# A change to a kernel

A Trainium2 kernel in raw Bass. Each change is traced through the code before it is run; then its result is given, and at the end why.

## The inputs

From the reference program:

~~~python
kernel_name = 'mk_adaln_d1_jaxref_r2_3463e7'
_drawn_inputs = setup_inputs
def setup_inputs(seed: int=0):
    np.random.seed(seed)
    _w = jnp.asarray
    def _L0_attn_setup():
        import jax, jax.numpy as jnp
        import numpy as np
        D_MODEL = 512
        N_HEAD = 16
        SEG = 128
        HEAD_DIM = D_MODEL // N_HEAD
        SCALE = 1.0 / HEAD_DIM ** 0.5
        key = jax.random.key(seed)
        ks = jax.random.split(key, 9)
        B, L, D = (4, 2048, D_MODEL)
        s = 1.0 / np.sqrt(D)
        x = jax.random.normal(ks[0], (B, L, D), dtype=jnp.float32)
        Wq = jax.random.uniform(ks[1], (D, D), jnp.float32, -s, s)
        bq = jax.random.uniform(ks[2], (D,), jnp.float32, -s, s)
        Wk = jax.random.uniform(ks[3], (D, D), jnp.float32, -s, s)
        bk = jax.random.uniform(ks[4], (D,), jnp.float32, -s, s)
        Wv = jax.random.uniform(ks[5], (D, D), jnp.float32, -s, s)
        bv = jax.random.uniform(ks[6], (D,), jnp.float32, -s, s)
        Wo = jax.random.uniform(ks[7], (D, D), jnp.float32, -s, s)
        bo = jax.random.uniform(ks[8], (D,), jnp.float32, -s, s)
        return {'x': x, 'Wq': Wq, 'bq': bq, 'Wk': Wk, 'bk': bk, 'Wv': Wv, 'bv': bv, 'Wo': Wo, 'bo': bo}
    _L0_attn_in = _L0_attn_setup()
    def _L0_ffn_setup():
        import jax, jax.numpy as jnp
        import numpy as np
        B, S, D, H, E = (8, 1024, 512, 2048, 16)
        key = jax.random.key(seed)
        ks = jax.random.split(key, 4)
        sd = 1.0 / np.sqrt(D).astype(np.float32)
        sh = 1.0 / np.sqrt(H).astype(np.float32)
        return {'x': jax.random.normal(ks[0], (B, S, D), jnp.float32), 'Wg': jax.random.normal(ks[1], (D, E), jnp.float32) * sd, 'bg': jnp.zeros((E,), jnp.float32), 'W1': jax.random.normal(ks[2], (E, D, H), jnp.float32) * sd, 'b1': jnp.zeros((E, H), jnp.float32), 'W2': jax.random.normal(ks[3], (E, H, D), jnp.float32) * sh, 'b2': jnp.zeros((E, D), jnp.float32)}
    _L0_ffn_in = _L0_ffn_setup()
    _L0_c = _w((lambda *s: np.random.randn(*s).astype(np.float32) * 0.05)(4, 512))
    _L0_wmod = _w((lambda *s: np.random.randn(*s).astype(np.float32) * 0.05)(512, 6 * 512) * 512 ** (-0.5))
    _d = {'L0_attn_x': _L0_attn_in['x'], 'L0_attn_Wq': _L0_attn_in['Wq'], 'L0_attn_bq': _L0_attn_in['bq'], 'L0_attn_Wk': _L0_attn_in['Wk'], 'L0_attn_bk': _L0_attn_in['bk'], 'L0_attn_Wv': _L0_attn_in['Wv'], 'L0_attn_bv': _L0_attn_in['bv'], 'L0_attn_Wo': _L0_attn_in['Wo'], 'L0_attn_bo': _L0_attn_in['bo'], 'L0_ffn_Wg': _L0_ffn_in['Wg'], 'L0_ffn_bg': _L0_ffn_in['bg'], 'L0_ffn_W1': _L0_ffn_in['W1'], 'L0_ffn_b1': _L0_ffn_in['b1'], 'L0_ffn_W2': _L0_ffn_in['W2'], 'L0_ffn_b2': _L0_ffn_in['b2'], 'L0_c': _L0_c, 'L0_wmod': _L0_wmod}
    _x0 = _d['L0_attn_x']
    _d['L0_attn_x'] = jax.random.normal(jax.random.fold_in(jax.random.key(seed), 1), (4, 2048, 512), dtype=_x0.dtype)
    del _x0
    return _d
def setup_inputs(seed=0):
    import zlib
    import numpy as np
    out = dict(_drawn_inputs(seed))
    spreads = {'L0_ffn_bg': (0.0, 0.466), 'L0_ffn_b1': (0.0, 0.8), 'L0_ffn_b2': (0.0, 0.8)}
    factors = {'L0_attn_bq': 25.503, 'L0_attn_bk': 64.0, 'L0_attn_bv': 6.748, 'L0_attn_bo': 7.74}
    for name, (base, spread) in spreads.items():
        noise = np.random.default_rng([zlib.crc32(name.encode()), seed]).standard_normal(out[name].shape)
        drawn = base * np.exp(spread * noise) if base else spread * noise
        out[name] = jnp.asarray(drawn.astype(out[name].dtype))
    for name, factor in factors.items():
        out[name] = (out[name] * factor).astype(out[name].dtype)
    return out
~~~

## The kernel

This version passes the check below. Parts that the changes do not touch are left out, as marked.

~~~python
from contextlib import ExitStack
import concourse.bass as bass
from concourse import mybir
F32 = mybir.dt.float32
F32R = mybir.dt.float32r
BF16 = mybir.dt.bfloat16
I32 = mybir.dt.int32
ACT = mybir.ActivationFunctionType
ALU = mybir.AluOpType
AX_X = mybir.AxisListType.X
P = 128
GS = 4
# ... lines 13 to 20 left out
SA, CA, GA, SB, CB, GB, VC = range(7)
class Group:
    def __init__(self, half, par):
        self.half, self.par, self.n = half, par, half * 2 + par
    def plus(self, k):
        q = self.par + k
        return Group(self.half + q // 2, q % 2)
def build_block(nc, x, wq, bq, wk, bk, wv, bv, wo, bo, wg, bg, w1, b1, w2, b2, cond, wmod, out):
    NBATCH, L, D = x.shape
    T = NBATCH * L
    KC = D // P
    NG = T // ROWS
    GPB = L // ROWS
    NSEG = T // P
    E = wg.shape[1]
    H = w1.shape[2]
# ... lines 37 to 39 left out
    HC = HB // P
# ... lines 41 to 48 left out
    KB = 1024
# ... lines 50 to 68 left out
    def over(start, *tensors):
        made = []
        for name, shape, dt in tensors:
            t, start = at(name, shape, dt, start)
            made.append(t)
        return made
    ident = keep("ident", [P, P], F32)
# ... lines 76 to 79 left out
    QUAD = P // KC
    wg_s = keep("wg_s", [P, KC, QUAD], F32)
    b1_col = keep("b1_col", [P, E * H // P], F32)
# ... lines 83 to 85 left out
    mod_col = keep("mod_col", [P, 2, KC, NBATCH], F32)
# ... lines 87 to 99 left out
     VE2, MN2, RS2, NR2, QC, QCS, QRAW) = (per_tok[:, i, :] for i in range(24))
    stats = [keep(f"stats{i}", [P, GS, 6], F32) for i in range(2)]
    mv = [keep(f"mv{i}", [P, GS, 2], F32) for i in range(2)]
# ... lines 103 to 109 left out
    bv_pad = keep("bv_pad", [P, KC, QUAD], F32)
    quad_sum = keep("quad_sum", [P, NSEG], F32)
# ... lines 112 to 115 left out
    r_m, r_v, r_xa, r_ht, r_split, r_xr = (region(16) for _ in range(6))
    r_gt, r_u, r_h2, r_h2t, r_p = region(8), region(16), region(16), region(8), region(6)
    r_tab, r_raw0 = region(32), region(8)
    full = [P, KC, D]
    m_hi, m_lo = over(r_m, ("m_hi", full, F32R), ("m_lo", full, F32R))
    v_hi, v_lo = over(r_v, ("v_hi", full, F32R), ("v_lo", full, F32R))
    xa = over(r_xa, ("xa0", full, F32), ("xa1", full, F32))
    ht = over(r_ht, ("ht0", full, F32), ("ht1", full, F32))
    ht_hi, ht_lo = over(r_split, ("ht_hi", full, F32R), ("ht_lo", full, F32R))
    xr = over(r_xr, ("xr0", full, F32), ("xr1", full, F32))
    gt, = over(r_gt, ("gt", full, F32))
    u_hi, u_lo = over(r_u, ("u_hi", full, F32R), ("u_lo", full, F32R))
    h2 = over(r_h2, ("h2_0", full, F32), ("h2_1", full, F32))
    h2t, = over(r_h2t, ("h2t", full, F32))
    seg_sq = [P, GS, P]
    prob, pt_hi, pt_lo = over(r_p, ("prob", seg_sq, F32), ("pt_hi", seg_sq, F32R), ("pt_lo", seg_sq, F32R))
    logit_parts, qc_junk = over(cursor[0], ("logit_parts", [P, ROWS], F32), ("qc_junk", [P, D], F32))
    batch_rows = [P, NBATCH, D]
    ga_tab, cb_tab, sb_tab, vc_tab = over(r_tab, *((f"{k}_tab", batch_rows, F32) for k in ("ga", "cb", "sb", "vc")))
    wq_s, wk_s = over(r_xr, ("wq_s", full, F32), ("wk_s", full, F32))
# ... lines 136 to 142 stand in the diff
    wm_s = [wm_a, wm_b, wm_d, wm_c, wm_b, wm_a]
    modr, sc_rows = over(r_h2, ("modr", [NBATCH, 7, D], F32), ("sc_rows", [NBATCH, D], F32))
    g_x, g_a, g_b = over(r_p, ("g_x", [NSEG, D], F32), ("g_a", [NSEG, D], F32), ("g_b", [NSEG, D], F32))
    b1_rows, bo_row, bqk, hg_t = over(r_tab, ("b1_rows", [P, 2, P], F32), ("bo_row", [1, D], F32),
                                      ("bqk", [NBATCH, 2, D], F32), ("hg_t", [P, KC, NSEG], F32))
    g_split, brow, u_row, gg_t = over(r_tab + 8 * KB, ("g_split", [NSEG, 3, D], BF16), ("brow", [P, D], F32),
                                      ("u_row", [1, D], F32), ("gg_t", [P, KC, NSEG], F32))
    sg, pg, pg_t, table_init, sc_tmp, bias_rows, g_c, m_f3 = over(
        r_tab + 16 * KB, ("sg", [NSEG, NSEG], F32), ("pg", [NSEG, P], F32),
        ("pg_t", [NSEG, NSEG], F32), ("table_init", [P, E * CAP // P, 2], I32),
        ("sc_tmp", [NBATCH, D], F32), ("bias_rows", [3 * KC, P], F32),
        ("g_c", [NSEG, D], F32), ("m_f3", [P, D], F32))
    m_f.append(m_f3)
# ... lines 156 to 176 left out
    banks = [stack.enter_context(nc.psum_tensor(f"bank{i}", [P, 512], F32)) for i in range(8)]
    big, (t1_last, pt_bank, lg_bank, pos_bank) = banks[:4], banks[4:]
    s_bank = big[3]
    y_bank, h_bank = banks[:4], banks[4:]
    def sem(name):
        return stack.enter_context(nc.semaphore(name))
    made = sem("made")
    ident_made = sem("ident_made")
    init_made = sem("init_made")
    wg_cleared = sem("wg_cleared")
    cond_in, bias_in, wv_in, wo_in, summ_in = (sem(f"{k}_in") for k in ("cond", "bias", "wv", "wo", "summ"))
    wqk_in = [sem(f"wqk_in{k}") for k in range(KC)]
    wm_in = [sem(f"wm_in{i}") for i in range(6)]
# ... lines 190 to 196 stand in the diff
    vcg_in, qcg_in = sem("vcg_in"), sem("qcg_in")
    tab_in, qc_in, late_tab_in = sem("tab_in"), sem("qc_in"), sem("late_tab_in")
    gsum_stats, gsum_rstd, gsum_xn, gsum_step = (sem(f"gsum_{k}") for k in ("stats", "rstd", "xn", "step"))
    gsum_masked, gsum_negb, gsum_exp, gsum_prob = (sem(f"gsum_{k}") for k in ("masked", "negb", "exp", "prob"))
    g_split_done, g_stored, table_cleared = sem("g_split_done"), sem("g_stored"), sem("table_cleared")
# ... lines 202 to 239 left out
    def wait_past(eng, s, n):
        if not isinstance(n, int) or n > 0:
            eng.wait_ge(s, n)
    def stand_alone(eng, passed):
        eng.sem_inc(passed, 1)
    def chunk(k):
        return slice(k * P, (k + 1) * P)
# ... lines 247 to 249 left out
        return rows[bass.ds(g.n * ROWS, ROWS), :].rearrange("(s p) d -> p s d", p=P)
    def t1_bank(g, k):
        return t1_last if k == KC - 1 and not (isinstance(g.n, int) and g.n == 0) else big[k]
    def split3(pe, o, a_hi, a_lo, b_hi, b_lo, start, stop):
# ... lines 254 to 267 stand in the diff
            wait_past(eng, g2_done, (NB - 1) * e)
        elif b == 1:
            wait_past(eng, y_full, GS * e)
        else:
# ... lines 272 to 274 left out
    def _(sp):
        def w_rows(w):
            return w.rearrange("(c p) n -> p c n", p=P)
        def load_x(g):
            sp.dma_start(xa[g.par][:], group_rows(x_rows, g)).then_inc(x_in[g.par], 16)
        for k in range(KC):
            sp.dma_start(wk_s[:, k, :], wk[chunk(k), :]).then_inc(wqk_in[k], 16)
            sp.dma_start(wq_s[:, k, :], wq[chunk(k), :]).then_inc(wqk_in[k], 16)
# ... lines 283 to 298 stand in the diff
        sp.dma_start(b1_rows[:], b1.rearrange("e (c p) -> (e c) p", p=P).rearrange("(t r) p -> r t p", r=P)) \
            .then_inc(b1_in, 16)
        sp.wait_ge(wg_cleared, 1)
        sp.dma_start(wg_s[:, :, 0:E], wg.rearrange("(c p) e -> p c e", p=P)).then_inc(wg_in, 16)
        sp.wait_ge(init_made, 2)
        sp.dma_start(table_dram.rearrange("(p a) c -> p a c", p=P), table_init[:]).then_inc(table_cleared, 16)
        sp.wait_ge(pro_full, FIRST4 + 1)
        for m in (GA, SB, CB, GB):
            load_wmod(m)
        sp.wait_ge(mod_fixed, 1)
        sp.dma_start(mod_dram[:, VC, :], modr[:, VC, :]).then_inc(vc_stored, 16)
# ... lines 310 to 313 left out
        for b in range(NBATCH):
            seg = slice(b * (NSEG // NBATCH), (b + 1) * (NSEG // NBATCH))
            sp.dma_start(g_b[seg, :], mod_dram[b:b + 1, VC, :].to_broadcast([NSEG // NBATCH, D])).then_inc(vcg_in, 16)
            sp.dma_start(q_const_g[seg, :], qc_dram[b:b + 1, :].to_broadcast([NSEG // NBATCH, 1])).then_inc(qcg_in, 16)
        sp.dma_start(vc_tab[:], spread(VC, P)).then_inc(tab_in, 16)
        sp.dma_start(qc_bc[:], qc_dram.rearrange("b a -> a b").to_broadcast([P, NBATCH])).then_inc(qc_in, 16)
        sp.wait_ge(pro_full, LATE4 + 1)
        load_x(Group(0, 1))
        sp.wait_ge(mod_fixed, 2)
        sp.dma_start(mod_dram[:, 0:VC, :], modr[:, 0:VC, :]).then_inc(mod_stored, 16)
# ... lines 324 to 326 left out
        sp.wait_ge(pro_evac, PRO_END)
# ... lines 328 to 385 left out
        sp.dma_start(b2_bc[:], b2[0:1, :].to_broadcast([P, D])).then_inc(b2_in, 16)
        def expert(e, first, last):
            for b in range(NB):
# ... lines 389 to 395 left out
                if b == 1 and not first:
                    sp.wait_ge(y_taken, 4 * e)
                    stand_alone(sp, sp_passed)
                    sp.dma_start(b2_bc[:], b2[bass.ds(e, 1), :].to_broadcast([P, D])).then_inc(b2_in, 16)
# ... lines 400 to 405 left out
        for j in range(GS):
            sp.wait_ge(y_sent[j], 16 * E)
    @block.tensor
    def _(pe):
# ... lines 410 to 416 stand in the diff
                last = pe.matmul(pro_bank(MCH + c)[:, :], wq_s[:, k, chunk(c)], wk_s[:, k, :],
# ... lines 418 to 424 stand in the diff
                                ident[0:NBATCH, 0:NBATCH])
# ... lines 426 to 432 stand in the diff
            first, end = k == 0, k == KC - 1
            pe.matmul(quadrant(FIRST4, 0, 1), bias_col[:, k:k + 1], wk_s[:, k, :], start=first, stop=end)
            pe.matmul(quadrant(FIRST4, 1, NBATCH), bk_cols[:, k, :], wq_s[:, k, :], start=first, stop=end)
# ... lines 436 to 468 stand in the diff
                if not first and k < KC - 1:
                    pe.wait_ge(u_split, 4 * g.n - 4 + k + 1)
                for s in range(GS):
                    last = pe.transpose(t1_bank(g, k)[:, chunk(s)], xa[g.par][:, s, chunk(k)], ident[:])
                last.then_inc(t1_full, 1)
        def g_tile(g, j):
            for k in range(KC):
                if j == 0:
                    pe.wait_ge(ht_split, 4 * g.n + k + 1)
# ... lines 478 to 488 stand in the diff
            pe.wait_ge(wm_in[m], 16)
        bank_free(LATE4)
        for k in range(KC):
            for j, m in enumerate((GA, SB, CB, GB)):
# ... lines 493 to 524 stand in the diff
        for i, row in enumerate((SB, CB)):
            for k in range(KC):
                at_col = (i * KC + k) * NBATCH
# ... lines 528 to 547 stand in the diff
            pe.wait_ge(route, RT * g.n + 6)
            flat = onehot[:].rearrange("p s e -> p (s e)")
            pe.matmul(pos_bank[:, 0:GS * E], tri[:], flat, start=True, stop=False)
            pe.matmul(pos_bank[:, 0:GS * E].rearrange("p (s e) -> p s e", e=E), ones[:],
                      count[:].unsqueeze(1).to_broadcast([P, GS, E]), start=False, stop=False)
            for s in range(GS - 1):
                last = pe.matmul(pos_bank[:, (s + 1) * E:GS * E].rearrange("p (s e) -> p s e", e=E), ones[:],
                                 onehot[:, s:s + 1, :].to_broadcast([P, GS - 1 - s, E]),
                                 start=False, stop=(s == GS - 2))
            last.then_inc(pos_full, 1)
        def turn_parts():
            for s in range(GS):
                last = pe.transpose(pt_bank[:, chunk(s)], logit_parts[:, chunk(s)], ident[:])
# ... lines 561 to 633 left out
        def iteration(i, cur, prev, prev2, nxt, prev3, last_turn=False):
            n = i.n
            p1, p2 = i.plus(-1), i.plus(-2)
            g_tiles = cur and not (isinstance(n, int) and n == 0)
# ... lines 638 to 683 left out
                return
            if cur:
                for s in range(GS):
                    if prev:
                        pe.wait_ge(av_taken, 4 * p1.n + s + 1)
# ... lines 689 to 694 stand in the diff
                transpose_xn(i.plus(1), False)
            if prev2:
                router(p2)
            if cur:
                pe.wait_ge(u_split, 4 * n + 4)
# ... lines 700 to 734 left out
        def hidden(n, half, parity, e, rows):
            first_block = isinstance(half, int) and half == 0 and parity == 0
            pe.wait_ge(w1_split, n + 1)
            def product(slots):
                for j in range(HC):
                    if not first_block:
                        pe.wait_ge(relu_done, 4 * n + j - 3)
                    for k in range(KC):
                        if parity == 0 and j == 0:
                            pe.wait_ge(bt_split, 4 * e + k + 1)
                        last = split3(pe, h_bank[j][:, 0:slots], w1_hi[parity][:, k, chunk(j)],
                                      w1_lo[parity][:, k, chunk(j)], bt_hi[:, k, 0:slots], bt_lo[:, k, 0:slots],
                                      k == 0, k == KC - 1)
                    last.then_inc(h1_full, 1)
# ... lines 749 to 758 left out
        def results(e, b, rows, between=lambda: None):
# ... lines 760 to 773 left out
            def passed_over():
                if b == NB - 1:
                    pe.sem_inc(y_full, 1)
# ... lines 777 to 813 left out
    @block.scalar
    def _(act):
        def copy_out(q, dst, src, scale=1.0):
            act.wait_ge(pro_full, q + 1)
# ... lines 818 to 823 stand in the diff
        act.wait_ge(pro_full, BCOL + 1)
        act.activation(bias_col[:], pro_bank(BCOL)[:, 0:3 * KC], ACT.Copy)
        act.wait_ge(init_made, DVE_MADE)
# ... lines 827 to 845 stand in the diff
                act.wait_ge(pro_evac, MCOL + 1)
                for rows in (ht_hi, ht[g.par]):
                    ins = act.activation(rows[:, k, :], t1_bank(g, k)[:, :], ACT.Identity,
                                         bias=mod_col[:, 0, k, bass.ds(batch_of(g), 1)],
                                         scale=mod_col[:, 1, k, bass.ds(batch_of(g), 1)])
                ins.then_inc(ht_full, 1)
# ... lines 852 to 883 stand in the diff
        add_u(Group(0, 0), 3)
        act.wait_ge(pro_full, SCOL + 1)
        act.activation(cb_col[:].rearrange("p k b -> p (k b)"), pro_bank(SCOL)[:, KC * NBATCH:2 * KC * NBATCH], ACT.Copy)
# ... lines 887 to 893 stand in the diff
                act.activation(prob[:, s, :], bank[:, chunk(s)], ACT.Exp, bias=NEGB[:, s:s + 1], scale=SCALE,
                               accum_out=PSUMS[:, s:s + 1]).then_inc(exp_done, 1)
        def router_exp(g):
            act.wait_ge(route, RT * g.n + 3)
            act.activation(lg_e[:], lg_d[:], ACT.Exp).then_inc(route_exp, 1)
        def empty_u(g, s):
            act.wait_ge(u_full, 4 * g.n + s + 1)
            act.activation(u_hi[:, s, :], big[s][:, :], ACT.Copy).then_inc(u_hi_done, 1)
        def empty_parts(g):
            act.wait_ge(parts_full, g.n + 1)
            act.activation(logit_parts[:], lg_bank[:, :], ACT.Copy).then_inc(parts_out, 1)
        def probs_high(g):
            act.wait_ge(pt_full, g.n + 1)
            act.activation(pt_hi[:].rearrange("p s t -> p (s t)"), pt_bank[:, :], ACT.Copy).then_inc(pt_hi_done, 1)
        def normalise2(g, s):
            act.activation(h2[g.par][:, s, :], xr[g.par][:, s, :], ACT.Identity, bias=NR2[:, s:s + 1],
                           scale=RS2[:, s:s + 1]).then_inc(xn2_done, 1)
        def last_turns():
# ... lines 912 to 926 left out
            act.activation(w1_hi[0][:], raw[0][:], ACT.Copy).then_inc(w1_hi_done, 1)
            act.wait_ge(s_full, NG)
            for j in range(GS):
                act.activation(xh[:, j, :].rearrange("p (a b) -> p a b", b=P),
                               ident[:].unsqueeze(1).to_broadcast([P, KC, P]), ACT.Copy, scale=0.0).then_inc(xh_cleared, 1)
            for k in range(KC):
                act.wait_ge(h2t_full, 4 * Z1.n + k + 1)
                act.activation(h2t[:, k, :], big[k][:, :], ACT.Identity,
                               bias=sb_col[:, k, batch_of(Z1):batch_of(Z1) + 1]).then_inc(h2t_done, 1)
# ... lines 936 to 943 left out
            for k in range(KC):
                act.wait_ge(h2t_full, 4 * Z.n + k + 1)
                act.activation(h2t[:, k, :], big[k][:, :], ACT.Identity,
                               bias=sb_col[:, k, batch_of(Z):batch_of(Z) + 1],
                               scale=cb_col[:, k, batch_of(Z):batch_of(Z) + 1]).then_inc(h2t_done, 1)
            empty_parts(Z)
            router_exp(Z)
        def iteration(i, cur, prev, prev2, nxt, prev3, last_turn=False):
            n = i.n
            p1, p2 = i.plus(-1), i.plus(-2)
            g_tiles = cur and not (isinstance(n, int) and n == 0)
# ... lines 955 to 961 left out
            if prev2:
                for k in range(KC):
                    act.wait_ge(h2t_full, 4 * p2.n + k + 1)
                    act.activation(h2t[:, k, :], big[(k + 2) % 4][:, :], ACT.Identity,
                                   bias=sb_col[:, k, bass.ds(batch_of(p2), 1)]).then_inc(h2t_done, 1)
# ... lines 967 to 999 left out
        def w2_high(n, e, b):
            act.wait_ge(w2_in[b % 2], 16 * (NB // 2 * e + b // 2 + 1))
            results_done(act, e, b)
            act.activation(w2_hi[b % 2][:], raw[2 * (b % 2) + 1][:], ACT.Copy).then_inc(w2_hi_done, 1)
        def relu(e, b, j):
# ... lines 1005 to 1010 left out
            bias = b1_col[:, bass.ds(e * (H // P) + b * HC + j, 1)]
            act.activation(h1_hi[b % 2][:, j, :], h_bank[j][:, :], ACT.Relu, bias=bias)
            act.activation(h1_f[:, j, :], h_bank[j][:, :], ACT.Relu, bias=bias).then_inc(relu_done, 1)
# ... lines 1014 to 1019 left out
        def rows_high(e):
            for k in range(KC):
                act.wait_ge(bt_full, 4 * e + k + 1)
                act.activation(bt_hi[:, k, :], h_bank[k][:, :], ACT.Copy).then_inc(bt_hi_done, 1)
# ... lines 1024 to 1042 left out
    def _(dve):
# ... lines 1044 to 1049 left out
        dve.memset(pg[:], 0.0).then_inc(init_made, 1)
        dve.memset(half_neg[:], -0.5).then_inc(init_made, 1)
        dve.memset(bv_pad[:], 0.0).then_inc(init_made, 1)
        dve.memset(quad_sum[:], 0.0).then_inc(init_made, 1)
        dve.wait_ge(init_made, DVE_MADE)
        for k in range(KC):
            dve.memset(quad_sum[k * QUAD:k * QUAD + 1, :], 1.0).then_inc(init_made, 1)
        dve.wait_ge(sc_exp, 1)
        dve.tensor_scalar(sc_tmp[:], sc_tmp[:], 1.0, None, ALU.add).then_inc(sc_step, 1)
# ... lines 1059 to 1061 left out
        dve.tensor_tensor(sc_rows[:], sc_rows[:], sc_tmp[:], ALU.mult).then_inc(sc_ready, 1)
        def half_stats(g, lo):
            both = slice(lo, lo + 2)
            for s in range(lo, lo + 2):
                dve.wait_ge(x2_ready, 4 * g.n + s + 1)
                dve.bn_stats(stats[1][:, s, :], xr[g.par][:, s, :]).then_inc(ln2_step, 1)
            dve.wait_ge(ln2_step, 8 * g.n + 2 * lo + 2)
            for s in range(lo, lo + 2):
                dve.bn_aggr(mv[1][:, s, :], stats[1][:, s, :]).then_inc(ln2_step, 1)
            dve.wait_ge(ln2_step, 8 * g.n + 2 * lo + 4)
            dve.tensor_scalar(VE2[:, both], mv[1][:, both, 1], EPS, None, ALU.add).then_inc(ln2_ready, 1)
            dve.tensor_scalar(MN2[:, both], mv[1][:, both, 0], -1.0, None, ALU.mult).then_inc(ln2_ready, 1)
        def layer_stats(g, rows, step, ready, per_step, st, mvt, ve, mn, used, parts=P, segs=GS):
            used()
            for s in range(segs):
                dve.bn_stats(st[0:parts, s, :], rows[:, s, :]).then_inc(step, 1)
            dve.wait_ge(step, per_step * g + segs)
            stand_alone(dve, dve_passed)
            for s in range(segs):
                dve.bn_aggr(mvt[0:parts, s, :], st[0:parts, s, :]).then_inc(step, 1)
            dve.wait_ge(step, per_step * g + 2 * segs)
            dve.tensor_scalar(ve[0:parts, 0:segs], mvt[0:parts, 0:segs, 1], EPS, None, ALU.add).then_inc(ready, 1)
            dve.tensor_scalar(mn[0:parts, 0:segs], mvt[0:parts, 0:segs, 0], -1.0, None, ALU.mult).then_inc(ready, 1)
        def stats1(g):
# ... lines 1086 to 1101 stand in the diff
            ins.then_inc(fix_step, 1)
            dve.wait_ge(fix_step, fix[0])
        dve.wait_ge(pro_evac, FIRST4 + 1)
        dve.wait_ge(bqk_in, 32)
        link(dve.scalar_tensor_tensor(out=sc_tmp[:], in0=bqk[:, 0, :], scalar=1.0, in1=bqk[:, 1, :], op0=ALU.mult,
                                      op1=ALU.mult, accum_out=q_const[0:NBATCH, 1:2]))
        link(dve.scalar_tensor_tensor(out=sc_tmp[:], in0=modr[:, VC, :], scalar=1.0, in1=modr[:, SA, :], op0=ALU.mult,
                                      op1=ALU.mult, accum_out=q_const[0:NBATCH, 2:3]))
# ... lines 1110 to 1128 stand in the diff
                                 accum_out=q_const[0:NSEG, 3:4]).then_inc(gsum_step, 1)
        dve.wait_ge(gsum_step, 3)
        dve.wait_ge(qcg_in, 16 * NBATCH)
        dve.tensor_scalar(q_const[0:NSEG, 3:4], q_const[0:NSEG, 3:4], q_const_g[:, 0:1], SCALE, ALU.add, ALU.mult) \
            .then_inc(gsum_step, 1)
        dve.wait_ge(pro_evac, LATE4 + 1)
        floor_gate(GA)
        floor_gate(GB)
        link(dve.tensor_scalar(modr[:, CB, :], modr[:, CB, :], 1.0, None, ALU.add))
        dve.sem_inc(mod_fixed, 1)
        dve.wait_ge(gsum_masked, 2)
        dve.reduce_max(MX[0:NSEG, 0:1], sg[:], AX_X).then_inc(gsum_step, 1)
        dve.wait_ge(gsum_step, 5)
        dve.scalar_tensor_tensor(out=MXC[0:NSEG, 0:1], in0=MX[0:NSEG, 0:1], scalar=SCALE, in1=q_const[0:NSEG, 3:4],
                                 op0=ALU.mult, op1=ALU.add).then_inc(gsum_step, 1)
        dve.wait_ge(gsum_step, 6)
        dve.tensor_tensor(NEGB[0:NSEG, 0:1], q_const[0:NSEG, 3:4], MXC[0:NSEG, 0:1], ALU.subtract).then_inc(gsum_negb, 1)
        dve.wait_ge(gsum_exp, 1)
        dve.reciprocal(PREC[0:NSEG, 0:1], PSUMS[0:NSEG, 0:1]).then_inc(gsum_step, 1)
        dve.wait_ge(gsum_step, 7)
        dve.tensor_scalar(pg[:, 0:NSEG], pg[:, 0:NSEG], PREC[0:NSEG, 0:1], None, ALU.mult).then_inc(gsum_prob, 1)
        dve.wait_ge(pro_evac, BROW + 1)
        dve.wait_ge(bo_in, 16)
        dve.tensor_tensor(brow[0:1, :], brow[0:1, :], bo_row[:], ALU.add).then_inc(brow_ready, 1)
        dve.wait_ge(pro_evac, TG + 1)
        dve.tensor_copy(g_split[:, 0, :], g_a[:]).then_inc(gsum_step, 1)
        dve.wait_ge(gsum_step, 8)
        dve.tensor_tensor(g_x[:], g_a[:], g_split[:, 0, :], ALU.subtract).then_inc(gsum_step, 1)
        dve.wait_ge(gsum_step, 9)
        dve.tensor_copy(g_split[:, 1, :], g_x[:]).then_inc(gsum_step, 1)
        dve.wait_ge(gsum_step, 10)
        dve.tensor_tensor(g_split[:, 2, :], g_x[:], g_split[:, 1, :], ALU.subtract).then_inc(g_split_done, 1)
        dve.wait_ge(pro_evac, PRO_END)
# ... lines 1162 to 1165 left out
        def query_row(g, s):
            wait_past(dve, qc_raw, 4 * g.n + s)
            dve.scalar_tensor_tensor(out=qc_junk[:], in0=xa[g.par][:, s, :], scalar=1.0,
                                     in1=vc_tab[:, bass.ds(batch_of(g), 1), :].rearrange("p b d -> p (b d)"),
                                     op0=ALU.mult, op1=ALU.mult, accum_out=QRAW[:, s:s + 1]).then_inc(qc_raw, 1)
# ... lines 1171 to 1176 left out
        def route_logits(g):
# ... lines 1178 to 1180 left out
            dve.tensor_reduce(lg[:], parts[:, :, 0:E, :], AX_X, ALU.add).then_inc(lg_step, 1)
            dve.wait_ge(lg_step, g.n + 1)
            dve.tensor_tensor(lg[:], lg[:], bg_bc[:].unsqueeze(1).to_broadcast(tok4), ALU.add).then_inc(route, 1)
# ... lines 1184 to 1186 left out
            dve.tensor_tensor(lg_d[:], lg[:], LG_MX.unsqueeze(2).to_broadcast(tok4), ALU.subtract).then_inc(route, 1)
            dve.wait_ge(route, r + 3)
            dve.scalar_tensor_tensor(out=lg_v[:], in0=lg_d[:], scalar=0.0, in1=eidx[:], op0=ALU.is_ge,
                                     op1=ALU.mult).then_inc(route, 1)
# ... lines 1191 to 1195 left out
        def route_slots(g):
# ... lines 1197 to 1204 left out
            dve.tensor_scalar(OVER, RANK, float(CAP), float(NO_TOKEN), ALU.is_ge, ALU.mult).then_inc(route, 1)
# ... lines 1206 to 1220 left out
            dve.tensor_scalar(slot_i[g.par][:], SLOT_A, float(E * CAP), None, ALU.add).then_inc(route, 1)
            dve.tensor_reduce(osum[:], onehot[:].rearrange("p s e -> p e s"), AX_X, ALU.add).then_inc(route, 1)
            dve.wait_ge(route, r + 16)
            dve.tensor_tensor(count[:], count[:], osum[:], ALU.add).then_inc(route, 1)
# ... lines 1225 to 1229 left out
        def largest(g, bank):
# ... lines 1231 to 1237 left out
            dve.tensor_tensor(NEGB, QCS2[g.par], MXC, ALU.subtract).then_inc(negb_ready, 1)
# ... lines 1239 to 1244 left out
        def probs_low(g):
            dve.wait_ge(pt_hi_done, g.n + 1)
            dve.tensor_tensor(pt_lo[:].rearrange("p s t -> p (s t)"), pt_bank[:, :],
                              pt_hi[:].rearrange("p s t -> p (s t)").bitcast(F32), ALU.subtract).then_inc(pt_split, 1)
# ... lines 1249 to 1363 left out
        def result_rows(e, finish=False):
# ... lines 1365 to 1367 left out
            for i in range(GS):
# ... lines 1369 to 1373 left out
                dve.tensor_tensor(yo[:, j, :], y_bank[j][:, :], b2_bc[:], ALU.add).then_inc(y_taken, 1)
# ... lines 1375 to 1439 left out
    def _(pool):
# ... lines 1441 to 1462 left out
        def inverse_root(g, ready, step, ve, mn, rs, nr, parts=P, segs=GS):
# ... lines 1464 to 1538 left out
        def gather(rows, source, tokens, done, n=T):
# ... lines 1540 to 1604 left out
~~~

## The check

Each version is built for the chip and then run in the instruction-level simulator with its race detector on. The run must end, and the outputs must be finite and agree with the reference within bounds. A version can fail by a data race, a semaphore race, a deadlock, NaN or inf, wrong values, a read of memory that it has not written, or a refusal by the build. The simulator fills memory that was never written with NaN and refuses most reads of bytes that still belong to an earlier tile.

## Change 1, to the kernel above

~~~diff
--- before.py
+++ after.py
@@ -136,7 +136,10 @@
     wv_s, wo_s = over(r_u, ("wv_s", full, F32), ("wo_s", full, F32))
     *m_f, g_u = over(cursor[0], *((f"m_f{c}", [P, D], F32) for c in range(KC - 1)), ("g_u", [NSEG, D], F32))
     wo_t, = over(r_h2t, ("wo_t", full, F32))
-    vo_f, = over(r_raw0, ("vo_f", full, F32))
+    wv_hi, wv_lo = over(r_split, ("wv_hi", full, F32R), ("wv_lo", full, F32R))
+    wo_hi, = over(r_gt, ("wo_hi", full, F32R))
+    wo_lo, = over(r_raw0, ("wo_lo", full, F32R))
+    vo_f, = over(r_u, ("vo_f", full, F32))
     wm_a, = over(r_xa + 8 * KB, ("wm_a", full, F32))
     wm_b, = over(r_ht + 8 * KB, ("wm_b", full, F32))
     wm_c, wm_d = over(r_xr, ("wm_c", full, F32), ("wm_d", full, F32))
@@ -190,7 +193,7 @@
     wg_in, bg_in, bo_in, bqk_in, b1_in = (sem(f"{k}_in") for k in ("wg", "bg", "bo", "bqk", "b1"))
     pro_full, pro_evac = sem("pro_full"), sem("pro_evac")
     sc_step, sc_exp, sc_ready = sem("sc_step"), sem("sc_exp"), sem("sc_ready")
-    m_step, v_step, m_split, v_split = sem("m_step"), sem("v_step"), sem("m_split"), sem("v_split")
+    cast_made, split_made, wv_hi_done, hg_step = (sem(k) for k in ("cast_made", "split_made", "wv_hi_done", "hg_step"))
     fix_step, mod_fixed = sem("fix_step"), sem("mod_fixed")
     vc_stored, mod_stored = sem("vc_stored"), sem("mod_stored")
     brow_ready = sem("brow_ready")
@@ -254,14 +257,15 @@
         pe.matmul(o, a_hi, b_hi, start=start, stop=False)
         pe.matmul(o, a_hi, b_lo, start=False, stop=False)
         return pe.matmul(o, a_lo, b_hi, start=False, stop=stop)
-    (MCH, SCT, BCOL, FIRST4, WOT, UCOL, MCOL, VCH, HGT, LATE4, GROWS, GGT, SG, BROW, SCOL, PGT, TG,
-     B1T, PRO_END) = (0, 4, 5, 6, 7, 11, 12, 13, 17, 18, 19, 20, 21, 22, 23, 24, 25, 26, 27)
+    (MCH, SCT, BCOL, WOT, FIRST4, UCOL, MCOL, VCH, BROW, B1T, LATE4, GROWS, GGT, SG, SCOL, PGT, TG,
+     PRO_END) = (0, 4, 5, 6, 10, 11, 12, 13, 17, 18, 19, 20, 21, 22, 23, 24, 25, 26)
     def pro_bank(q):
-        return banks[q % 8 if q < HGT else 4 + q % 4]
+        return banks[q % 8 if q < BROW else 4 + q % 4]
     def quadrant(q, j, rows):
         return pro_bank(q)[j * QUAD:j * QUAD + rows, :]
     Z3, Z2, Z1, Z = (Group(NG // 2 - 2 + q // 2, q % 2) for q in range(4))
     POOL_MADE = 9
+    SPLIT_WV, SPLIT_M, SPLIT_WO, SPLIT_V = 0, KC, 2 * KC, 3 * KC
     DVE_MADE = 9
     def results_done(eng, e, b):
         if b == 0:
@@ -283,16 +287,16 @@
         sp.dma_start(sc_rows[:], cond).then_inc(cond_in, 16)
         for i, b in enumerate((bq, bk, bv)):
             sp.dma_start(bias_rows[KC * i:KC * (i + 1), :], b.rearrange("(c p) -> c p", p=P)).then_inc(bias_in, 16)
-        load_x(Group(0, 0))
+        sp.dma_start(wv_s[:], w_rows(wv)).then_inc(wv_in, 16)
+        sp.dma_start(wo_s[:], w_rows(wo)).then_inc(wo_in, 16)
         def load_wmod(m):
             sp.dma_start(wm_s[m][:], wmod[:, m * D:(m + 1) * D].rearrange("(c p) n -> p c n", p=P)) \
                 .then_inc(wm_in[m], 16)
         load_wmod(0)
         load_wmod(1)
+        load_x(Group(0, 0))
         for i, b in enumerate((bq, bk)):
             sp.dma_start(bqk[:, i, :], b.rearrange("(a d) -> a d", a=1).to_broadcast([NBATCH, D])).then_inc(bqk_in, 16)
-        sp.dma_start(wo_s[:], w_rows(wo)).then_inc(wo_in, 16)
-        sp.dma_start(wv_s[:], w_rows(wv)).then_inc(wv_in, 16)
         sp.dma_start(g_x[:], x_rows.rearrange("(n p) d -> n p d", p=P)[:, 0, :]).then_inc(summ_in, 16)
         sp.dma_start(bo_row[:], bo.rearrange("(a d) -> a d", a=1)).then_inc(bo_in, 16)
         sp.dma_start(bg_bc[:], bg.rearrange("(a d) -> a d", a=1).to_broadcast([P, E])).then_inc(bg_in, 16)
@@ -410,7 +414,10 @@
         def product(q, last):
             last.then_inc(pro_full, 1)
         def bank_free(q):
-            wait_past(pe, pro_evac, q - 7 if q < HGT else q - 3)
+            wait_past(pe, pro_evac, q - 7 if q < BROW else q - 3)
+        pe.wait_ge(ident_made, 2)
+        for _ in range(6):
+            pe.matmul(banks[7][:, 0:P], ident[:], ident[:], start=True, stop=True)
         for k in range(KC):
             pe.wait_ge(wqk_in[k], 32)
             for c in range(KC):
@@ -418,7 +425,6 @@
                                  start=(k == 0), stop=(k == KC - 1))
                 if k == KC - 1:
                     product(MCH + c, last)
-        pe.wait_ge(ident_made, 2)
         pe.wait_ge(sc_ready, 1)
         for k in range(KC):
             last = pe.transpose(pro_bank(SCT)[:, k * NBATCH:(k + 1) * NBATCH], sc_rows[:, chunk(k)],
@@ -426,7 +432,14 @@
         product(SCT, last)
         pe.wait_ge(bias_in, 48)
         product(BCOL, pe.transpose(pro_bank(BCOL)[:, 0:3 * KC], bias_rows[:], ident[0:3 * KC, 0:3 * KC]))
+        pe.wait_ge(wo_in, 16)
+        for c in range(KC):
+            bank_free(WOT + c)
+            for k in range(KC):
+                last = pe.transpose(pro_bank(WOT + c)[:, chunk(k)], wo_s[:, k, chunk(c)], ident[:])
+            product(WOT + c, last)
         pe.wait_ge(pro_evac, BCOL + 1)
+        bank_free(FIRST4)
         for m in (SA, CA):
             pe.wait_ge(wm_in[m], 16)
         for k in range(KC):
@@ -436,33 +449,40 @@
             pe.matmul(quadrant(FIRST4, 2, NBATCH), sc_t[:, k, :], wm_s[SA][:, k, :], start=first, stop=end)
             last = pe.matmul(quadrant(FIRST4, 3, NBATCH), sc_t[:, k, :], wm_s[CA][:, k, :], start=first, stop=end)
         product(FIRST4, last)
-        pe.wait_ge(wo_in, 16)
-        for c in range(KC):
-            bank_free(WOT + c)
+        def columns():
+            pe.wait_ge(pro_evac, FIRST4 + 1)
+            bank_free(UCOL)
             for k in range(KC):
-                last = pe.transpose(pro_bank(WOT + c)[:, chunk(k)], wo_s[:, k, chunk(c)], ident[:])
-            product(WOT + c, last)
-        pe.wait_ge(pro_evac, FIRST4 + 1)
-        bank_free(UCOL)
+                last = pe.transpose(pro_bank(UCOL)[:, k:k + 1], u_row[:, chunk(k)], ident[0:1, 0:1])
+            product(UCOL, last)
+            pe.wait_ge(mod_fixed, 1)
+            bank_free(MCOL)
+            for i, row in enumerate((SA, CA)):
+                for k in range(KC):
+                    at_col = (i * KC + k) * NBATCH
+                    last = pe.transpose(pro_bank(MCOL)[:, at_col:at_col + NBATCH], modr[:, row, chunk(k)],
+                                        ident[0:NBATCH, 0:NBATCH])
+            product(MCOL, last)
         for k in range(KC):
-            last = pe.transpose(pro_bank(UCOL)[:, k:k + 1], u_row[:, chunk(k)], ident[0:1, 0:1])
-        product(UCOL, last)
-        pe.wait_ge(mod_fixed, 1)
-        bank_free(MCOL)
-        for i, row in enumerate((SA, CA)):
-            for k in range(KC):
-                at_col = (i * KC + k) * NBATCH
-                last = pe.transpose(pro_bank(MCOL)[:, at_col:at_col + NBATCH], modr[:, row, chunk(k)],
-                                    ident[0:NBATCH, 0:NBATCH])
-        product(MCOL, last)
-        pe.wait_ge(wv_in, 16)
-        pe.wait_ge(pro_evac, WOT + KC)
-        for c in range(KC):
-            bank_free(VCH + c)
-            for k in range(KC):
-                last = pe.matmul(pro_bank(VCH + c)[:, :], wv_s[:, k, chunk(c)], wo_t[:, k, :],
-                                 start=(k == 0), stop=(k == KC - 1))
-            product(VCH + c, last)
+            if k == KC - 1:
+                columns()
+            pe.wait_ge(split_made, SPLIT_WO + k + 1)
+            for c in range(KC):
+                if k == 0:
+                    bank_free(VCH + c)
+                last = split3(pe, pro_bank(VCH + c)[:, :], wv_hi[:, k, chunk(c)], wv_lo[:, k, chunk(c)],
+                              wo_hi[:, k, :], wo_lo[:, k, :], k == 0, k == KC - 1)
+                if k == KC - 1:
+                    product(VCH + c, last)
+        bank_free(BROW)
+        for k in range(KC):
+            last = pe.matmul(quadrant(BROW, k, QUAD), bv_pad[:, k, :], wo_t[:, k, :], start=True, stop=True)
+        product(BROW, last)
+        pe.wait_ge(b1_in, 16)
+        bank_free(B1T)
+        for t in range(2):
+            last = pe.transpose(pro_bank(B1T)[:, chunk(t)], b1_rows[:, t, :], ident[:])
+        product(B1T, last)
         def transpose_xn(g, first):
             pe.wait_ge(xn_done, 4 * g.n + 4)
             for k in range(KC):
@@ -478,11 +498,6 @@
                 last = split3(pe, big[j][:, :], m_hi[:, k, chunk(j)], m_lo[:, k, chunk(j)], ht_hi[:, k, :],
                               ht_lo[:, k, :], k == 0, k == KC - 1)
             last.then_inc(gt_full, 1)
-        pe.wait_ge(gsum_xn, 1)
-        bank_free(HGT)
-        for k in range(KC):
-            last = pe.transpose(pro_bank(HGT)[:, k * NSEG:(k + 1) * NSEG], g_a[:, chunk(k)], ident[0:NSEG, 0:NSEG])
-        product(HGT, last)
         pe.wait_ge(pro_evac, VCH + KC)
         transpose_xn(Group(0, 0), True)
         for m in (GA, SB, CB, GB):
@@ -493,32 +508,32 @@
                 last = pe.matmul(quadrant(LATE4, j, NBATCH), sc_t[:, k, :], wm_s[m][:, k, :],
                                  start=(k == 0), stop=(k == KC - 1))
         product(LATE4, last)
-        pe.wait_ge(pro_evac, HGT + 1)
+        pe.wait_ge(gsum_xn, 1)
         bank_free(GROWS)
+        for k in range(KC):
+            last = pe.transpose(pro_bank(GROWS)[:, k * NSEG:(k + 1) * NSEG], g_a[:, chunk(k)], ident[0:NSEG, 0:NSEG])
+        last.then_inc(hg_step, 1)
+        pe.wait_ge(split_made, SPLIT_M + KC)
+        g_tile(Group(0, 0), 0)
+        pe.wait_ge(hg_step, 3)
         for k in range(KC):
             pe.matmul(pro_bank(GROWS)[0:NSEG, :], hg_t[:, k, :], m_f[k][:], start=(k == 0), stop=(k == KC - 1))
             last = pe.matmul(pro_bank(GROWS)[NSEG:2 * NSEG, :], hg_t[:, k, :], vo_f[:, k, :],
                              start=(k == 0), stop=(k == KC - 1))
         product(GROWS, last)
-        pe.wait_ge(m_split, KC)
-        g_tile(Group(0, 0), 0)
+        g_tile(Group(0, 0), 1)
         pe.wait_ge(pro_evac, GROWS + 1)
         bank_free(GGT)
         for k in range(KC):
             last = pe.transpose(pro_bank(GGT)[:, k * NSEG:(k + 1) * NSEG], g_x[:, chunk(k)], ident[0:NSEG, 0:NSEG])
         product(GGT, last)
-        g_tile(Group(0, 0), 1)
+        g_tile(Group(0, 0), 2)
         pe.wait_ge(pro_evac, GGT + 1)
         bank_free(SG)
         for k in range(KC):
             last = pe.matmul(pro_bank(SG)[0:NSEG, 0:NSEG], gg_t[:, k, :], hg_t[:, k, :],
                              start=(k == 0), stop=(k == KC - 1))
         product(SG, last)
-        bank_free(BROW)
-        for k in range(KC):
-            last = pe.matmul(quadrant(BROW, k, QUAD), bv_pad[:, k, :], wo_t[:, k, :], start=True, stop=True)
-        product(BROW, last)
-        g_tile(Group(0, 0), 2)
         g_tile(Group(0, 0), 3)
         pe.wait_ge(mod_fixed, 2)
         bank_free(SCOL)
@@ -528,20 +543,17 @@
                 last = pe.transpose(pro_bank(SCOL)[:, at_col:at_col + NBATCH], modr[:, row, chunk(k)],
                                     ident[0:NBATCH, 0:NBATCH])
         product(SCOL, last)
-        pe.wait_ge(gsum_prob, 1)
-        bank_free(PGT)
-        product(PGT, pe.transpose(pro_bank(PGT)[:, 0:NSEG], pg[:], ident[0:NSEG, 0:NSEG]))
-        pe.wait_ge(brow_ready, 1)
-        pe.wait_ge(pro_evac, PGT + 1)
-        bank_free(TG)
-        pe.matmul(pro_bank(TG)[0:NSEG, :], pg_t[:], g_u[:], start=True, stop=False)
-        product(TG, pe.matmul(pro_bank(TG)[0:NSEG, :], quad_sum[:], brow[:], start=False, stop=True))
-        pe.wait_ge(b1_in, 16)
-        bank_free(B1T)
-        for t in range(2):
-            last = pe.transpose(pro_bank(B1T)[:, chunk(t)], b1_rows[:, t, :], ident[:])
-        product(B1T, last)
-        pe.wait_ge(v_split, KC)
+        def summary_probs():
+            pe.wait_ge(gsum_prob, 1)
+            bank_free(PGT)
+            product(PGT, pe.transpose(pro_bank(PGT)[:, 0:NSEG], pg[:], ident[0:NSEG, 0:NSEG]))
+        def summary_rows():
+            pe.wait_ge(brow_ready, 1)
+            pe.wait_ge(pro_evac, PGT + 1)
+            bank_free(TG)
+            pe.matmul(pro_bank(TG)[0:NSEG, :], pg_t[:], g_u[:], start=True, stop=False)
+            product(TG, pe.matmul(pro_bank(TG)[0:NSEG, :], quad_sum[:], brow[:], start=False, stop=True))
+        pe.wait_ge(split_made, SPLIT_V + KC)
         pe.wait_ge(wg_in, 16)
         pe.wait_ge(made, POOL_MADE)
         def ranks(g):
@@ -689,6 +701,11 @@
                     else:
                         pe.wait_ge(gt_done, 4 * n + s + 1)
                     values(s)
+                    if not g_tiles:
+                        if s == 0:
+                            summary_probs()
+                        elif s == 1:
+                            summary_rows()
             if cur and not g_tiles:
                 pe.wait_ge(pro_evac, PRO_END)
             if nxt:
@@ -818,6 +835,9 @@
             act.activation(dst, src, ACT.Copy, scale=scale).then_inc(pro_evac, 1)
         act.wait_ge(cond_in, 16)
         act.activation(sc_tmp[:], sc_rows[:], ACT.Exp, scale=-1.0).then_inc(sc_exp, 1)
+        act.wait_ge(wv_in, 16)
+        for k in range(KC):
+            act.activation(wv_hi[:, k, :], wv_s[:, k, :], ACT.Copy).then_inc(wv_hi_done, 1)
         for c in range(KC):
             copy_out(MCH + c, m_f[c][:], pro_bank(MCH + c)[:, :])
         copy_out(SCT, sc_t[:].rearrange("p k b -> p (k b)"), pro_bank(SCT)[:, 0:KC * NBATCH])
@@ -827,19 +847,19 @@
         act.activation(bv_pad[:, :, 0], pro_bank(BCOL)[:, 2 * KC:3 * KC], ACT.Copy)
         act.activation(bk_cols[:], pro_bank(BCOL)[:, KC:2 * KC].unsqueeze(2).to_broadcast([P, KC, NBATCH]),
                        ACT.Copy).then_inc(pro_evac, 1)
+        for c in range(KC):
+            copy_out(WOT + c, wo_t[:, c, :], pro_bank(WOT + c)[:, :])
         act.wait_ge(pro_full, FIRST4 + 1)
         act.activation(modr[:, VC, :], quadrant(FIRST4, 1, NBATCH), ACT.Copy)
         act.activation(modr[:, SA, :], quadrant(FIRST4, 2, NBATCH), ACT.Copy)
         act.activation(modr[:, CA, :], quadrant(FIRST4, 3, NBATCH), ACT.Copy)
         copy_out(FIRST4, u_row[:], quadrant(FIRST4, 0, 1))
-        for c in range(KC):
-            copy_out(WOT + c, wo_t[:, c, :], pro_bank(WOT + c)[:, :])
         copy_out(UCOL, u_col[:], pro_bank(UCOL)[:, 0:KC])
-        act.wait_ge(gsum_rstd, 2)
-        act.activation(g_a[:], g_x[:], ACT.Identity, bias=NR2[0:NSEG, 0:1], scale=RS2[0:NSEG, 0:1]).then_inc(gsum_xn, 1)
         copy_out(MCOL, mod_col[:].rearrange("p i k b -> p (i k b)"), pro_bank(MCOL)[:, 0:2 * KC * NBATCH])
         for c in range(KC):
             copy_out(VCH + c, vo_f[:, c, :], pro_bank(VCH + c)[:, :])
+        act.wait_ge(gsum_rstd, 2)
+        act.activation(g_a[:], g_x[:], ACT.Identity, bias=NR2[0:NSEG, 0:1], scale=RS2[0:NSEG, 0:1]).then_inc(gsum_xn, 1)
         def modulate(g):
             for k in range(KC):
                 act.wait_ge(t1_full, 4 * g.n + k + 1)
@@ -852,32 +872,26 @@
         def add_u(g, j):
             act.wait_ge(gt_full, 4 * g.n + j + 1)
             act.activation(gt[:, j, :], big[j][:, :], ACT.Identity, bias=u_col[:, j:j + 1]).then_inc(gt_done, 1)
-        act.wait_ge(pro_full, HGT + 1)
-        for k in range(KC):
-            for b in range(NBATCH):
-                seg = slice(b * (NSEG // NBATCH), (b + 1) * (NSEG // NBATCH))
-                ins = act.activation(hg_t[:, k, seg], pro_bank(HGT)[:, k * NSEG + seg.start:k * NSEG + seg.stop],
-                                     ACT.Identity, bias=mod_col[:, 0, k, b:b + 1], scale=mod_col[:, 1, k, b:b + 1])
-        ins.then_inc(pro_evac, 1)
         modulate(Group(0, 0))
+        copy_out(BROW, brow[:], pro_bank(BROW)[:, :], scale=2.0)
+        copy_out(B1T, b1_col[:], pro_bank(B1T)[:, 0:2 * P])
         act.wait_ge(pro_full, LATE4 + 1)
         act.activation(modr[:, SB, :], quadrant(LATE4, 1, NBATCH), ACT.Copy)
         act.activation(modr[:, CB, :], quadrant(LATE4, 2, NBATCH), ACT.Copy)
         act.activation(modr[:, GB, :], quadrant(LATE4, 3, NBATCH), ACT.Copy)
         copy_out(LATE4, modr[:, GA, :], quadrant(LATE4, 0, NBATCH))
+        add_u(Group(0, 0), 0)
         act.wait_ge(pro_full, GROWS + 1)
         act.activation(g_u[:], pro_bank(GROWS)[NSEG:2 * NSEG, :], ACT.Copy)
         copy_out(GROWS, g_x[:], pro_bank(GROWS)[0:NSEG, :])
-        add_u(Group(0, 0), 0)
+        add_u(Group(0, 0), 1)
         act.wait_ge(pro_full, GGT + 1)
         for k in range(KC):
             ins = act.activation(gg_t[:, k, :], pro_bank(GGT)[:, k * NSEG:(k + 1) * NSEG], ACT.Identity,
                                  bias=u_col[:, k:k + 1])
         ins.then_inc(pro_evac, 1)
-        add_u(Group(0, 0), 1)
+        add_u(Group(0, 0), 2)
         copy_out(SG, sg[:], pro_bank(SG)[0:NSEG, 0:NSEG])
-        copy_out(BROW, brow[:], pro_bank(BROW)[:, :], scale=2.0)
-        add_u(Group(0, 0), 2)
         act.wait_ge(gsum_negb, 1)
         act.activation(pg[:, 0:NSEG], sg[:], ACT.Exp, bias=NEGB[0:NSEG, 0:1], scale=SCALE,
                        accum_out=PSUMS[0:NSEG, 0:1]).then_inc(gsum_exp, 1)
@@ -887,7 +901,6 @@
         copy_out(SCOL, sb_col[:].rearrange("p k b -> p (k b)"), pro_bank(SCOL)[:, 0:KC * NBATCH])
         copy_out(PGT, pg_t[:], pro_bank(PGT)[0:NSEG, 0:NSEG])
         copy_out(TG, g_a[:], pro_bank(TG)[0:NSEG, :])
-        copy_out(B1T, b1_col[:], pro_bank(B1T)[:, 0:2 * P])
         def exps(g, bank):
             act.wait_ge(negb_ready, g.n + 1)
             for s in range(GS):
@@ -1086,16 +1099,19 @@
             dve.wait_ge(x_in[g.par], 16 * (g.half + 1))
             layer_stats(g.n, xa[g.par], ln1_step, ln1_ready, 8, stats[0], mv[0], VE1, MN1,
                         lambda: wait_past(dve, xn_done, 4 * g.n))
-        def split_weights(q, src, hi, lo, done, step):
+        def split_weights(q, src, hi, lo, cast):
             for c in range(KC):
                 dve.wait_ge(pro_evac, q + c + 1)
-                dve.tensor_copy(hi[:, c, :], src[c]).then_inc(step, 1)
-                dve.wait_ge(step, c + 1)
-                dve.tensor_tensor(lo[:, c, :], src[c], hi[:, c, :].bitcast(F32), ALU.subtract).then_inc(done, 1)
+                dve.tensor_copy(hi[:, c, :], src[c]).then_inc(cast_made, 1)
+                dve.wait_ge(cast_made, cast + c + 1)
+                dve.tensor_tensor(lo[:, c, :], src[c], hi[:, c, :].bitcast(F32), ALU.subtract).then_inc(split_made, 1)
+        for k in range(KC):
+            dve.wait_ge(wv_hi_done, k + 1)
+            dve.tensor_tensor(wv_lo[:, k, :], wv_s[:, k, :], wv_hi[:, k, :].bitcast(F32), ALU.subtract) \
+                .then_inc(split_made, 1)
+        split_weights(MCH, [t[:] for t in m_f], m_hi, m_lo, 0)
+        split_weights(WOT, [wo_t[:, c, :] for c in range(KC)], wo_hi, wo_lo, KC)
         stats1(Group(0, 0))
-        split_weights(MCH, [t[:] for t in m_f], m_hi, m_lo, m_split, m_step)
-        dve.wait_ge(summ_in, 16)
-        layer_stats(0, g_x[:].unsqueeze(1), gsum_step, gsum_stats, 0, stats[1], mv[1], VE2, MN2, lambda: None, NSEG, 1)
         fix = [0]
         def link(ins):
             fix[0] += 1
@@ -1110,19 +1126,31 @@
         link(dve.tensor_tensor(q_const[0:NBATCH, 0:1], q_const[0:NBATCH, 1:2], q_const[0:NBATCH, 2:3], ALU.add))
         link(dve.tensor_scalar(modr[:, CA, :], modr[:, CA, :], 1.0, None, ALU.add))
         dve.tensor_tensor(modr[:, VC, :], modr[:, VC, :], modr[:, CA, :], ALU.mult).then_inc(mod_fixed, 1)
+        dve.wait_ge(summ_in, 16)
+        layer_stats(0, g_x[:].unsqueeze(1), gsum_step, gsum_stats, 0, stats[1], mv[1], VE2, MN2, lambda: None, NSEG, 1)
         def floor_gate(row):
             link(dve.tensor_scalar(sc_tmp[:], modr[:, row, :], 0.0, 2.0, ALU.is_ge, ALU.mult))
             link(dve.tensor_scalar(sc_tmp[:], sc_tmp[:], -1.0, None, ALU.add))
             link(dve.tensor_tensor(modr[:, row, :], modr[:, row, :], sc_tmp[:], ALU.mult))
             link(dve.scalar_tensor_tensor(out=modr[:, row, :], in0=modr[:, row, :], scalar=GATE_FLOOR, in1=sc_tmp[:],
                                           op0=ALU.max, op1=ALU.mult))
-        split_weights(VCH, [vo_f[:, c, :] for c in range(KC)], v_hi, v_lo, v_split, v_step)
+        split_weights(VCH, [vo_f[:, c, :] for c in range(KC)], v_hi, v_lo, 2 * KC)
         def split_rows(g):
             for k in range(KC):
                 dve.wait_ge(ht_full, 4 * g.n + k + 1)
                 dve.tensor_tensor(ht_lo[:, k, :], ht[g.par][:, k, :], ht_hi[:, k, :].bitcast(F32), ALU.subtract) \
                     .then_inc(ht_split, 1)
         split_rows(Group(0, 0))
+        def batch_cols(t):
+            return t.rearrange("p (k b r) -> p k b r", k=KC, b=NBATCH)
+        def each_summary(i):
+            return mod_col[:, i, :, :].unsqueeze(3).to_broadcast([P, KC, NBATCH, NSEG // NBATCH])
+        hg = batch_cols(hg_t[:].rearrange("p k n -> p (k n)"))
+        dve.wait_ge(pro_evac, MCOL + 1)
+        dve.wait_ge(hg_step, 1)
+        dve.tensor_tensor(hg, batch_cols(pro_bank(GROWS)[:, 0:KC * NSEG]), each_summary(1), ALU.mult).then_inc(hg_step, 1)
+        dve.wait_ge(hg_step, 2)
+        dve.tensor_tensor(hg, hg, each_summary(0), ALU.add).then_inc(hg_step, 1)
         dve.wait_ge(gsum_xn, 1)
         dve.wait_ge(vcg_in, 16 * NBATCH)
         dve.scalar_tensor_tensor(out=g_c[:], in0=g_a[:], scalar=1.0, in1=g_b[:], op0=ALU.mult, op1=ALU.mult,
~~~

### Trace

1. Hunks, in the diff's order.
 - Buffers: `wv_hi`/`wv_lo` on r_split (under `ht_hi`/`ht_lo`), `wo_hi` on r_gt (under `gt`), `wo_lo` on r_raw0; `vo_f` moves to r_u (under `wv_s`, `u_hi`).
 - Semaphores: `cast_made`, `split_made`, `wv_hi_done`, `hg_step` replace four split semaphores.
 - Prologue numbers: HGT goes; WOT 6, FIRST4 10, BROW 17, B1T 18, LATE4 19, PRO_END 26.
 - SP: wv and wo load earlier, x later.
 - PE: six warm-up matmuls in bank 7; WOT before FIRST4; VCH by `split3` with `columns()` inside; BROW and B1T early; summary transposes share the GROWS bank; PGT and TG move into iteration 0.
 - ACT: casts `wv_hi`, copies reordered, hg_t arithmetic removed.
 - DVE: three splits first, stats later, hg_t arithmetic added.

2. Do PE products and ACT copies keep one numbering? PE: MCH 0–3, SCT 4, BCOL 5, WOT 6–9, FIRST4 10; at k = 3 `columns()` gives UCOL 11 and MCOL 12, then VCH 13–16, BROW 17, B1T 18, LATE4 19, GROWS 20, GGT 21, SG 22, SCOL 23, PGT 24, TG 25. ACT copies: 0–3, 4, 5, WOT, FIRST4, UCOL, MCOL, VCH, BROW, B1T, LATE4, GROWS, GGT, SG, SCOL, PGT, TG. The sequences agree, and 26 increments equal PRO_END.

3. Banks under the new `pro_bank`. WOT 8 is bank 0, wait 1 (MCH 0 copied); FIRST4 10 is bank 2, wait 3; UCOL bank 3, wait 4; MCOL bank 4, wait 5. VCH 13–16 are banks 5, 6, 7, 0 with waits 6, 7, 8, 9, covering BCOL, WOT 6, 7, 8. From BROW on, 4 + q % 4: BROW is bank 5, wait 14 (VCH 13); B1T bank 6, wait 15; LATE4 bank 7, wait 16; GROWS bank 4, wait 17, beyond MCOL's 13; GGT bank 5, wait 18; SG bank 6, wait 19; SCOL bank 7, wait 20; PGT bank 4, wait 21; TG bank 5, wait 22. Each wait covers the previous owner. `transpose_xn(Group(0, 0), True)` uses banks 0–3 after `pro_evac` 17, past VCH 16 in bank 0.

4. Warm-up: `pe.wait_ge(ident_made, 2)` precedes reads of `ident`. Bank 7 is next written by WOT 7, also PE; the Trainium skill states that matmuls start and complete in program order. Nothing reads the junk, and the later writes start afresh.

5. Does interleaving four VCH groups spoil accumulation? Each has its own bank, with start at k = 0 only. The Trainium skill (PSUM) says a first matmul clears bits of its own bank and quadrants only; `columns()` at k = 3 writes banks 3 and 4, none of VCH's 5, 6, 7, 0. Partial sums survive.

6. `split_made` counts: DVE makes 1–4 for wv_lo, 5–8 for m, 9–12 for wo, 13–16 for v. PE waits 9..12 for VCH k = 0..3, 8 before `g_tile`, 16 before values. `cast_made` bases 0, KC, 2*KC give waits 1–4, 5–8, 9–12. One engine increments each, and counts agree.

7. First writers of new operands. `wv_hi` is an ACT Copy to F32R after `wv_in` 16, the form `u_hi` already uses; `wv_lo` subtracts after `wv_hi_done`. `wo_hi`/`wo_lo` come from `wo_t` after `pro_evac` 7..10. `split3` drops only lo·lo, as it does for m. Nothing is read unwritten.

8. Is `vo_f` written over `wv_s` too soon? ACT writes it after `pro_full` 14, whose matmul followed `split_made` 12, hence after every wv_lo read; ACT's own casts precede. Its 8 KiB stop before `wo_s`. Later `u_hi` overwrites `vo_f`: readers are GROWS on PE and the V split on DVE. `empty_u` waits `u_full`, issued after PE waited `split_made` 16 and after GROWS. Closed by that chain.

9. `ht_hi` over `wv_hi`: `modulate` follows ACT's VCH copies, and PE transposes follow `pro_evac` 17, so PE reads are over; `ht_lo` follows `ht_full`. `gt` over `wo_hi` is written after `gt_full`, later than VCH on PE. `wo_lo`'s last use precedes the point where `vo_f` used to be read in that region; the raw load lines are left out.

10. DMA moves. `load_wmod` for GA and SB lands on `wq_s`/`wk_s` and waits `pro_full` FIRST4 + 1 = 11, after the bias matmuls that read them. `load_x(Group(0, 0))` fills xa0; wm_a sits 8 KiB further.

11. hg_t on DVE: PE's transposes end with `hg_step` 1; DVE waits 1, multiplies bank 4 by `each_summary(1)`, makes 2, waits 2, adds `each_summary(0)`, makes 3; PE waits 3 before rewriting bank 4. Read and write are ordered, and each increment follows the previous. One PSUM input and one SBUF input are allowed. Views are [P, 4, 4, 16], three free dims, which fits the three-dimensional pattern of tensor_tensor. Column n maps to batch n // 16, matching the removed `seg`; index 1 was scale and 0 bias. `mod_col` is covered by `pro_evac` 13. The value is the same.

12. Could the mid-VCH `columns()` hang? It waits `pro_evac` 11 and `mod_fixed` 1. FIRST4 was issued earlier, and ACT copies it without VCH. DVE reaches `mod_fixed` after splits through WOT, `stats1` (x_in), FIRST4 and bqk_in; none need VCH. ACT then stops on `gsum_rstd` after VCH copies; DVE issues the summary stats right after `mod_fixed`, before its V split. Pool's lines are left out, but neither wait printed depends on `g_a`. No cycle.

13. Iteration 0: values(0) waits `gt_done` 1, then `summary_probs` waits `gsum_prob`. DVE gets there from SG, LATE4 and `gsum_exp`, with no need of PGT. After values(1), `summary_rows` waits `brow_ready` (BROW 17 copied long before) and `pro_evac` 25. ACT is at PGT then TG, past all four `add_u`, so values(2) and values(3) also start. ACT's `empty_u` and DVE's work after PRO_END come only after TG, and PE needs neither before TG. The existing `pe.wait_ge(pro_evac, PRO_END)` follows before banks 4 and 5 are reused. The body of `values` is left out.

14. Removed waits: `pro_evac` WOT + KC before VCH is replaced by `split_made` 12, which contains `pro_evac` 10; it also covers BROW's read of `wo_t`, and `bv_pad` was covered by BCOL + 1. The HGT waits go with HGT, replaced by `hg_step`.

15. Weighing: no fault stands. The riskiest new access is the DVE read of bank 4 between two PE writers, closed by `pe.wait_ge(hg_step, 3)`; the `vo_f` overlay of `wv_s` is next, closed by `split_made`. Residual doubt lies in left-out lines on Pool and SP. The forecast is a pass.

Verdict before the run: it passes the check (chance of passing: 86 in 100).

### Result

The version passed the check. It also gave the right result on a Trainium2 chip.

## Why change 1 passed

A near version failed with a semaphore race:

~~~text
SemaphoreRace: DVE (I-6581) waits for semaphore $125 pro_evac >= 20, which can be met by Activation (I-5210) (incremented it to 18), Activation (I-5212) (incremented it to 19), Activation (I-5218) (incremented it to 20) and also by Activation (I-5210) (incremented it to 18), Activation (I-5212) (incremented it to 19), Activation (I-5220) (incremented it to 21): on hardware the wait may pass after either.
~~~

From that version to this one (the hunks that bear on the fault; one other is left out):

~~~diff
--- before.py
+++ after.py
@@ -258,6 +258,6 @@
         pe.matmul(o, a_hi, b_lo, start=False, stop=False)
         return pe.matmul(o, a_lo, b_hi, start=False, stop=stop)
-    (MCH, SCT, BCOL, WOT, FIRST4, UCOL, MCOL, VCH, BROW, B1T, LATE4, HGT, GROWS, GGT, SG, SCOL, PGT, TG,
-     PRO_END) = (0, 4, 5, 6, 10, 11, 12, 13, 17, 18, 19, 20, 21, 22, 23, 24, 25, 26, 27)
+    (MCH, SCT, BCOL, WOT, FIRST4, UCOL, MCOL, VCH, BROW, B1T, LATE4, GROWS, GGT, SG, SCOL, PGT, TG,
+     PRO_END) = (0, 4, 5, 6, 10, 11, 12, 13, 17, 18, 19, 20, 21, 22, 23, 24, 25, 26)
     def pro_bank(q):
         return banks[q % 8 if q < BROW else 4 + q % 4]
@@ -510,12 +510,11 @@
         product(LATE4, last)
         pe.wait_ge(gsum_xn, 1)
-        bank_free(HGT)
+        bank_free(GROWS)
         for k in range(KC):
-            last = pe.transpose(pro_bank(HGT)[:, k * NSEG:(k + 1) * NSEG], g_a[:, chunk(k)], ident[0:NSEG, 0:NSEG])
-        product(HGT, last)
+            last = pe.transpose(pro_bank(GROWS)[:, k * NSEG:(k + 1) * NSEG], g_a[:, chunk(k)], ident[0:NSEG, 0:NSEG])
+        last.then_inc(hg_step, 1)
         pe.wait_ge(split_made, SPLIT_M + KC)
         g_tile(Group(0, 0), 0)
-        pe.wait_ge(pro_evac, HGT + 1)
-        bank_free(GROWS)
+        pe.wait_ge(hg_step, 3)
         for k in range(KC):
             pe.matmul(pro_bank(GROWS)[0:NSEG, :], hg_t[:, k, :], m_f[k][:], start=(k == 0), stop=(k == KC - 1))
@@ -882,6 +881,4 @@
         act.activation(modr[:, GB, :], quadrant(LATE4, 3, NBATCH), ACT.Copy)
         copy_out(LATE4, modr[:, GA, :], quadrant(LATE4, 0, NBATCH))
-        act.wait_ge(hg_made, 2)
-        act.sem_inc(pro_evac, 1)
         add_u(Group(0, 0), 0)
         act.wait_ge(pro_full, GROWS + 1)
@@ -1151,8 +1148,8 @@
         hg = batch_cols(hg_t[:].rearrange("p k n -> p (k n)"))
         dve.wait_ge(pro_evac, MCOL + 1)
-        dve.wait_ge(pro_full, HGT + 1)
-        dve.tensor_tensor(hg, batch_cols(pro_bank(HGT)[:, 0:KC * NSEG]), each_summary(1), ALU.mult).then_inc(hg_made, 1)
-        dve.wait_ge(hg_made, 1)
-        dve.tensor_tensor(hg, hg, each_summary(0), ALU.add).then_inc(hg_made, 1)
+        dve.wait_ge(hg_step, 1)
+        dve.tensor_tensor(hg, batch_cols(pro_bank(GROWS)[:, 0:KC * NSEG]), each_summary(1), ALU.mult).then_inc(hg_step, 1)
+        dve.wait_ge(hg_step, 2)
+        dve.tensor_tensor(hg, hg, each_summary(0), ALU.add).then_inc(hg_step, 1)
         dve.wait_ge(gsum_xn, 1)
         dve.wait_ge(vcg_in, 16 * NBATCH)
~~~

The fragile spot is the moved `hg_t` arithmetic: DVE now reads the `GROWS` bank between two PE writers. The order is one chain on `hg_step`. PE's last transpose makes 1; DVE waits 1, multiplies to 2, waits 2, adds to 3; `pe.wait_ge(hg_step, 3)` precedes the matmuls that rewrite the bank. Each increment is gated by the one before, so no wait can be met another way. All `pro_evac` increments printed here now ride on ACT activations.

The near version counted this step in `pro_evac`: ACT ran `act.wait_ge(hg_made, 2)` and `act.sem_inc(pro_evac, 1)` right after the `LATE4` copy. There `LATE4 + 1` is 20, which is DVE's wait before `floor_gate(GA)`. The message gives 18, 19, then 20 by I-5218 or 21 by I-5220: likely the `BROW`, `B1T` and `LATE4` copies and the bare increment. `hg_made` says nothing about the `LATE4` copy, so the bare increment could land first and make the 20 while `modr[:, GA, :]` is still being written.

The rule is in the message, and the Trainium skill's PSUM page supports it: sequencer instructions wait only for dispatch, not completion. The near version on a chip was not run.

The trace in hindsight. The forecast was right. Step 11 decided it, by following `hg_step` through 1, 2 and 3; step 2 showed the single numbering of ACT's copies. Step 11 has one false statement: "The value is the same". The removed ACT form does one fused multiply-add with a single rounding by the Trainium skill, while DVE multiplies, stores and then adds, so two roundings; the results agree only within the check's bounds. The counts recompute: 26 copies, waits 1 to 22 over the banks, `split_made` 8, 12 and 16. Steps 8, 9, 12 and 13 rested partly on left-out lines: the body of `values`, the raw loads and Pool. The pass settles those doubts for the simulator's run, and the chip result was right too.

To carry over. When a prologue step moves from one engine to another, check that the old engine does not keep its place in a shared count with a bare `sem_inc` behind an uncompleted copy; a semaphore of the step's own, incremented by the working instructions with each increment gated by the one before, keeps each wait tied to one order.
